# A change to a kernel

A Trainium2 kernel in raw Bass. Each change is traced through the code before it is run; then its result is given, and at the end why.

## The inputs

From the reference program:

~~~python
kernel_name = 'mk_conv_preact_d2_conv_nhwc1024_r4_ba72b6'
~~~

The reference program's inputs, by name, type and shape:

~~~text
x: float32 [8, 16, 16, 256]
L0_conv_w_qkv0: float32 [256, 768]
L0_conv_w_out0: float32 [256, 256]
L0_conv_w_qkv1: float32 [256, 768]
L0_conv_w_out1: float32 [256, 256]
L1_conv_Wq: float32 [256, 256]
L1_conv_bq: float32 [256]
L1_conv_Wk: float32 [256, 256]
L1_conv_bk: float32 [256]
L1_conv_Wv: float32 [256, 256]
L1_conv_bv: float32 [256]
L1_conv_Wo: float32 [256, 256]
L1_conv_bo: float32 [256]
L1_conv_sigma: float32 [1]
~~~

## The kernel

This version passes the check below. Parts that the changes do not touch are left out, as marked.

~~~python
import concourse.bass as bass
from concourse import mybir
from contextlib import ExitStack
FP32 = mybir.dt.float32
FP32R = mybir.dt.float32r
INT32 = mybir.dt.int32
ALU = mybir.AluOpType
ACT = mybir.ActivationFunctionType
AX = mybir.AxisListType
BATCHES, SIDE, DIM = 8, 16, 256
TOKENS = SIDE * SIDE
P = 128
TT = TOKENS // P
CC = DIM // P
# ... lines 15 to 17 left out
QUAD = 32
QUADS = P // QUAD
# ... lines 20 to 29 left out
GROUPS = TOKENS // QUAD
TURN = 2 * FOUR + QUAD
AHEAD, AGAIN = "ahead", "again"
ONLY_X, ONLY_X1, BOTH = slice(0, 1), slice(1, 2), slice(0, 2)
def tile_of(n):
    return 1 - n // TT, n % TT
def build(nc, x, w_qkv0, w_out0, w_qkv1, w_out1, wq, bq, wk, bk, wv, bv, wo, bo, sigma, out):
    with ExitStack() as ctx:
# ... lines 38 to 73 left out
        ident = sb("ident", [P, P])
# ... lines 75 to 83 left out
        x_blocks = sb("x_blocks", [P, CC, GROUPS, QUAD])
# ... lines 85 to 125 left out
        y_out = sb("y_out", [P, CC, GROUPS, QUAD])
        bias_col = sb("bias_col", [P, CC])
        move_gate = sb("move_gate", [P, 1])
        near_banks = [ctx.enter_context(nc.psum_tensor(f"bank{i}", [P, 512], FP32)) for i in range(2)]
        tiled = ctx.enter_context(nc.psum_tensor("tiled", [P, 2, 2, 512], FP32))
        far_banks = [ctx.enter_context(nc.psum_tensor(f"bank{i}", [P, 512], FP32)) for i in (6, 7)]
        bank = near_banks + [tiled[:, axis, half, :] for axis in range(2) for half in range(2)] + far_banks
        first_bank, stat_bank = [bank[0], bank[3]], bank[1]
        proj_bank, q_bank, y_bank = [bank[1], bank[0], bank[6], bank[3]], [bank[4], bank[5]], bank[2]
        t_bank, vp_banks, s_bank, at_bank, pv_bank = bank[1], [bank[0], bank[6]], bank[7], bank[7], bank[7]
        fold_bank, column_bank = bank[7], bank[6]
        last_y_bank, last_row_bank = [bank[2], bank[4]], bank[3]
        last_t_bank, last_vp_banks = [bank[0], bank[2]], [bank[6], bank[7]]
        last_s_bank, last_at_bank, last_pv_bank = [bank[3], bank[0]], [bank[2], bank[6]], [bank[7], bank[3]]
        t_last, at_last, y_last, x1b_last = x_in, q[:, 0, :, :], q[:, 1, :, :], k_v[:, 0, 0, :, :]
        vp_last = x_blocks[:, :, :, :].rearrange("p c g a -> p c (g a)")
        xt_first = attn
        x_loaded, x_half_loaded, stored = sem("x_loaded"), sem("x_half_loaded"), sem("stored")
        w_loaded = [sem(f"w_loaded{i}") for i in range(2)]
        qk_loaded, first_half_ready = sem("qk_loaded"), sem("first_half_ready")
        wout_loaded, l1_loaded, bias_loaded = sem("wout_loaded"), sem("l1_loaded"), sem("bias_loaded")
        iota_done, const_step, consts_ready = sem("iota_done"), sem("const_step"), sem("consts_ready")
        blank_ready = sem("blank_ready")
        head_ready = sem("head_ready")
        w_hi_done, w_split = sem("w_hi_done"), sem("w_split")
        fold_ready, fold_hi_done, fold_split = sem("fold_ready"), sem("fold_hi_done"), sem("fold_split")
        wot_ready, wot_done, bias_step = sem("wot_ready"), sem("wot_done"), sem("bias_step")
        r_split = sem("r_split")
        xt_ready, x_flipped, x_moved, y_flipped = sem("xt_ready"), sem("x_flipped"), sem("x_moved"), sem("y_flipped")
        blocks_loaded, last_row_ready = sem("blocks_loaded"), sem("last_row_ready")
        norm_step, stat_in, stat_sum = sem("norm_step"), sem("stat_in"), sem("stat_sum")
        var_ready, rstd_ready, coef_ready = sem("var_ready"), sem("rstd_ready"), sem("coef_ready")
        xn_ready = [sem(f"xn_ready{k}") for k in range(2)]
        xn_hi_done = [sem(f"xn_hi_done{k}") for k in range(2)]
        xn_split = [sem(f"xn_split{k}") for k in range(2)]
        turned = sem("turned")
        kv_proj, kv_taken = sem("kv_proj"), sem("kv_taken")
        v_cleared, v_placed = sem("v_cleared"), [sem(f"v_placed{axis}") for axis in range(2)]
        q_proj, q_taken = sem("q_proj"), sem("q_taken")
        pe_waited = sem("pe_waited")
        kv_ready, o_ready = sem("kv_ready"), sem("o_ready")
        kv_masked, kv_masked_act = sem("kv_masked"), sem("kv_masked_act")
        o_flipped = sem("o_flipped")
        o_hi_done, o_lo_done = sem("o_hi_done"), sem("o_lo_done")
        y_ready, x1_ready, x1b_ready = sem("y_ready"), sem("x1_ready"), sem("x1b_ready")
        t_ready, t_hi_done, t_lo_done = sem("t_ready"), sem("t_hi_done"), sem("t_lo_done")
        row_done = sem("row_done")
        vp_ready, vp_hi_done, vp_lo_done = sem("vp_ready"), sem("vp_hi_done"), sem("vp_lo_done")
        s_ready, logits_done, max_ready = sem("s_ready"), sem("logits_done"), sem("max_ready")
        exp_done, sums_inverted = sem("exp_done"), sem("sums_inverted")
        soft_step, attn_ready = sem("soft_step"), sem("attn_ready")
        at_ready, at_hi_done, at_lo_done = sem("at_ready"), sem("at_hi_done"), sem("at_lo_done")
        pv_ready, out_ready = sem("pv_ready"), sem("out_ready")
        last_o_taken = sem("last_o_taken")
        x1_half, last_norm, last_hi, last_split = sem("x1_half"), sem("last_norm"), sem("last_hi"), sem("last_split")
        last_t_ready, last_t_taken, last_v_taken = sem("last_t_ready"), sem("last_t_taken"), sem("last_v_taken")
        last_logits, last_max, last_exp, last_inverse = sem("last_logits"), sem("last_max"), sem("last_exp"), sem("last_inverse")
        last_scaled, last_weights_ready = sem("last_scaled"), sem("last_weights_ready")
        last_at_ready, last_at_taken, last_pv_ready, last_y_ready = (sem("last_at_ready"), sem("last_at_taken"),
                                                                     sem("last_pv_ready"), sem("last_y_ready"))
        x_dram = x.rearrange("b h w d -> b (h w) d")
# ... lines 187 to 199 stand in the diff
            def store_y(b):
                sp.wait_ge(y_flipped, b + 2)
                for g in range(QUADS):
                    sp.dma_start(blocks_of(out_dram, b)[g], y_out[g * QUAD:(g + 1) * QUAD, :, :, :]).then_inc(stored, 16)
            sp.dma_start(x_in[:, 0, :], x_dram[0, 0:P, :]).then_inc(x_loaded, 16)
            sp.dma_start(wl1[:, 0, :, :], wq.rearrange("(c p) n -> p c n", p=P)).then_inc(qk_loaded, 16)
            for axis, w in ((1, w_qkv1), (0, w_qkv0)):
                sp.dma_start(wqkv_in[:, axis, 0, :], w[0:P, :]).then_inc(w_loaded[axis], 16)
            sp.dma_start(wl1[:, 2, :, :], wo.rearrange("(c p) n -> p c n", p=P)).then_inc(l1_loaded, 16)
            for i, vector in enumerate((bq, bv)):
                sp.dma_start(bias_in[:, i, :], vector.rearrange("(c p) -> p c", p=P), allow_slow_non_contiguous=True).then_inc(bias_loaded, 16)
            sp.dma_start(wk_in[:, :, DIM], bk.rearrange("(c p) -> p c", p=P), allow_slow_non_contiguous=True).then_inc(bias_loaded, 16)
            sp.dma_start(sig[:, :], sigma.rearrange("(a n) -> a n", a=1).partition_broadcast(P)).then_inc(bias_loaded, 16)
            load_x(0)
            sp.dma_start(bo_row[:, :], bo.rearrange("(a n) -> a n", a=1).partition_broadcast(P)).then_inc(bias_loaded, 16)
            for axis, w in ((1, w_out1), (0, w_out0)):
                for j in range(QUADS):
                    four = j if axis == 0 else j ^ 1
                    sp.dma_start(wout_in[j * QUAD:(j + 1) * QUAD, axis, :, :],
                                 w[four * FOUR:(four + 1) * FOUR, :].rearrange("(a p) n -> p a n", a=2)).then_inc(wout_loaded, 16)
            def place_v(b, axis, sequences=range(SEQS)):
                sp.wait_ge(kv_taken, TILES * b + TT * (2 - axis))
                for s in sequences:
                    tokens = slice(s * SIDE, (s + 1) * SIDE)
                    sp.dma_start(v_wide[tokens, axis, :, s % NEAR, :], k_v[tokens, axis, :, 1, :]).then_inc(v_placed[axis], 16)
            def next_x(b, source):
                sp.wait_ge(x_flipped, b)
                load_x(source)
            def batch(b, has_two, x_ahead):
                place_v(b + 1, 1)
                place_v(b + 1, 0)
                if has_two:
                    store_y(b - 2)
                if x_ahead:
                    next_x(b + 3, LAST if x_ahead == AGAIN else b + 3)
            next_x(1, 1)
            sp.wait_ge(v_cleared, 1)
            place_v(0, 1, range(NEAR, SEQS))
            sp.wait_ge(v_cleared, 2)
            place_v(0, 0, range(SEQS - FEW))
            next_x(2, 2)
            batch(0, False, AHEAD)
            batch(1, False, AHEAD)
            with sp.Fori(2, BATCHES - 3) as b:
                batch(b, True, AHEAD)
# ... lines 245 to 254 stand in the diff
            pool.iota(iota_row[:, :], [[0, 1]], base=0, channel_multiplier=1).then_inc(iota_done, 1)
            for i, pattern in ((0, [[1, 256]]), (3, [[1, 32], [0, 8]]), (1, [[1, 16], [0, 16]]), (2, [[0, 16], [1, 16]])):
                pool.iota(iota_j[:, i, :], pattern, base=0, channel_multiplier=0).then_inc(iota_done, 1)
            def turn(b):
                if not (isinstance(b, int) and b == 0):
                    pool.wait_ge(q_proj, 2 * b)
                pool.wait_ge(xn_hi_done[0], b)
                pool.tensor_tensor(xn_lo[0][:, :, :], xn[0][:, :, :], xn_hi[0][:, :, :].bitcast(FP32), ALU.subtract).then_inc(xn_split[0], 1)
                for c in range(CC):
                    pool.tensor_tensor(xt_lo[:, c, :].rearrange("p (w h) -> p w h", w=SIDE), by_axis(xn[0][:, c, :], 0),
                                       by_axis(xn_hi[0][:, c, :].bitcast(FP32), 0), ALU.subtract)
                for c in range(CC):
                    last = pool.tensor_copy(xt_hi[:, c, :].rearrange("p (w h) -> p w h", w=SIDE), by_axis(xn_hi[0][:, c, :], 0))
                last.then_inc(turned, 1)
            def inverse_root(n, ks):
                pool.wait_ge(var_ready, n + 1)
                pool.tensor_tensor(rstd[:, ks, :], var_eps[:, ks, :], minus_half[:, ks, :], ALU.pow).then_inc(rstd_ready, 1)
            pool.memset(minus_half[:, :, :], -0.5).then_inc(iota_done, 1)
            def clear(axis):
                for t in range(TT):
                    for n in range(0, NEAR, 2):
                        last = pool.memset(v_wide[:, axis, t, n:n + 2, :], 0.0)
                last.then_inc(v_cleared, 1)
            pool.wait_ge(consts_ready, 1)
            clear(1)
            pool.wait_ge(iota_done, 6)
            inverse_root(0, ONLY_X)
            clear(0)
            def batch(b, has_prev):
                turn(b + 1)
                if has_prev:
                    add_bias(b - 1)
                    weights(b - 1)
                else:
                    pool.wait_ge(bias_step, 6)
                pool.wait_ge(x_flipped, b + 3)
                pool.wait_ge(x1_ready, b + 1)
                pool.tensor_tensor(move_gate[:, :], minus_half[:, 0, 0:1], minus_half[:, 0, 0:1], ALU.add)
                pool.tensor_copy(res[0][:, :, :], res[1][:, :, :]).then_inc(x_moved, 1)
                pool.wait_ge(x_moved, 2 * b + 1)
                pool.tensor_tensor(move_gate[:, :], minus_half[:, 0, 0:1], minus_half[:, 0, 0:1], ALU.add)
# ... lines 296 to 318 left out
            inverse_root(LAST + 2, ONLY_X1)
        @block.scalar
        def _(act):
# ... lines 322 to 363 left out
            def split_o(b, axis):
                act.wait_ge(o_flipped, 4 * b + 4 - axis)
                for p in range(CC):
                    last = act.activation(by_axis(o_hi[:, axis, p, :], axis), flipped(axis, p), ACT.Copy)
                last.then_inc(o_hi_done, 1)
# ... lines 369 to 382 left out
            def high_values(b, t):
                act.wait_ge(vp_ready, TT * b + t + 1)
                act.activation(vp_hi[:, t, :], vp_banks[t][:, 0:DIM], ACT.Copy).then_inc(vp_hi_done, 1)
            def batch(b, has_prev):
# ... lines 387 to 391 left out
                split_o(b, 1)
                split_o(b, 0)
# ... lines 394 to 425 left out
            def high_out():
                act.wait_ge(wout_loaded, 2 * QUADS * 16)
# ... lines 428 to 449 left out
                act.dma_start(v_wide[tokens, 0, :, s % NEAR, :], k_v[tokens, 0, :, 1, :]).then_inc(v_placed[0], 16)
            act.wait_ge(consts_ready, 2)
            take_q(0, 0, DIM ** -0.5)
            take_q(0, 1, DIM ** -0.5)
            mask_first(1)
            normalise(0, 1)
            mask_first(0).then_inc(kv_masked_act, 1)
            high_out()
            batch(0, False)
            with act.Fori(1, LAST) as b:
                batch(b, True)
            mask_kv(LAST)
            high_t(LAST - 1)
            high_values(LAST - 1, 0)
            high_values(LAST - 1, 1)
            split_o(LAST, 1)
            act.wait_ge(o_flipped, 4 * BATCHES)
            act.activation(by_axis(o_last[:, 0, :], 0), flipped(0, 0), ACT.Copy).then_inc(last_o_taken, 1)
            exponentials(LAST - 1, 0)
            exponentials(LAST - 1, 1)
            act.wait_ge(sums_inverted, LAST)
            for t in range(TT):
                last = act.activation(attn[:, t, :], exp_col[:, t, :], ACT.Copy, scale=inv_sum[:, 1, t:t + 1])
            last.then_inc(soft_step, 1)
            act.wait_ge(coef_ready, LAST + 3)
            act.wait_ge(xn_split[1], LAST)
            act.activation(xn[1][:, 0, :], x1[:, 0, :], ACT.Identity, bias=nbias[:, 1, 0:1], scale=rstd[:, 1, 0:1]
                           ).then_inc(last_norm, 1)
            act.wait_ge(last_norm, 1)
            act.activation(xn_hi[1][:, 0, :], xn[1][:, 0, :], ACT.Copy).then_inc(last_hi, 1)
            split_attn(LAST - 1, bank[4])
            act.wait_ge(last_t_ready, 1)
            act.activation(t_last[:, 0, :], last_t_bank[0][:, 0:TOKENS], ACT.Identity, bias=c1[:, 0:1]).then_inc(last_t_taken, 1)
            for t in range(TT):
                act.wait_ge(vp_ready, TT * LAST + t + 1)
                act.activation(vp_last[:, t, :], last_vp_banks[t][:, 0:DIM], ACT.Copy).then_inc(last_v_taken, 1)
            for t in range(TT):
                act.wait_ge(last_max, t + 1)
                act.activation(exp_row[:, t, :], log_row[:, t, :], ACT.Exp, bias=neg_max[:, 0, t:t + 1], accum_out=exp_sum[:, 0, t:t + 1])
                act.activation(exp_col[:, t, :], log_col[:, t, :], ACT.Exp, bias=neg_max[:, 1, t:t + 1], accum_out=exp_sum[:, 1, t:t + 1]
                               ).then_inc(last_exp, 1)
# ... lines 491 to 496 stand in the diff
            def const(inst):
                inst.then_inc(const_step, 1)
                steps[0] += 1
                dve.wait_ge(const_step, steps[0])
            dve.memset(scratch[:, 1, 0:P], 0.0).then_inc(blank_ready, 1)
            for c in range(CC):
                dve.memset(y_turned[:, c, 0:P], 0.0).then_inc(stored, STORE)
            dve.memset(y_turned[:, :, P:TOKENS], 0.0).then_inc(out_ready, 1)
            dve.wait_ge(iota_done, 1)
            for i, (shift_by, keep) in enumerate(((0, 0x7f), (4, 0x7f), (0, 15), (3, 0x7f))):
                dve.tensor_scalar(part_i[:, i:i + 1], iota_row[:, :], shift_by, keep, ALU.logical_shift_right, ALU.bitwise_and)
            const(dve.tensor_scalar(head_i[:, :], iota_row[:, :], 4, 3, ALU.logical_shift_right, ALU.bitwise_and))
            dve.tensor_copy(pi[:, :], part_i[:, :])
            dve.wait_ge(iota_done, 3)
            dve.tensor_copy(ji[:, 0, :], iota_j[:, 0, :])
            const(dve.tensor_copy(ji[:, 3, :], iota_j[:, 3, :]))
            dve.tensor_scalar(ident[:, :], ji[:, 0, 0:P], pi[:, 0:1], None, ALU.is_equal)
            dve.tensor_scalar(group_avg[:, :], ji[:, 3, 0:P], pi[:, 3:4], 1.0 / GROUP, ALU.is_equal, ALU.mult).then_inc(consts_ready, 1)
            def flip_x(b, dst):
                dve.wait_ge(blocks_loaded, STORE * (b + 1))
                if dst is x_new and not (isinstance(b, int) and b == 2):
                    dve.wait_ge(x_moved, 2 * (b - 2))
                dve.transpose(dst[:, :, :].rearrange("p c n -> p (c n)"), x_blocks[:, :, :, :].rearrange("p c g a -> p (c g a)")
                              ).then_inc(x_flipped, 1)
            def flip_y(b):
                dve.wait_ge(out_ready, b + 2)
                dve.wait_ge(stored, STORE * (b + 2))
                dve.transpose(y_out[:, :, :, :].rearrange("p c g a -> p (c g a)"), y_turned[:, :, :].rearrange("p c n -> p (c n)")
                              ).then_inc(y_flipped, 1)
            def moments_of(k, src):
                for c in range(CC):
                    last = dve.bn_stats(moments[:, k, c, :], src[c])
                return last
            def statistics(n, ks, last):
                last.then_inc(norm_step, 1)
                dve.wait_ge(norm_step, 4 * n + 1)
                dve.memset(gate[:, :], 0.0)
                for k in range(ks.start, ks.stop):
                    for c in range(CC):
                        last = dve.bn_aggr(mv[:, k, c, :], moments[:, k, c, :])
                last.then_inc(stat_in, 1)
            def spread(n, ks):
                cols = slice(ks.start * CC, ks.stop * CC)
                dve.wait_ge(stat_sum, 2 * n + 1)
                dve.tensor_copy(gmean[:, ks, :].rearrange("p k c -> p (k c)"), stat_bank[:, cols]).then_inc(norm_step, 1)
                dve.wait_ge(norm_step, 4 * n + 2)
                dve.tensor_tensor(shift[:, 0, ks, :], mv[:, ks, :, 0], gmean[:, ks, :], ALU.subtract).then_inc(norm_step, 1)
                dve.wait_ge(norm_step, 4 * n + 3)
                dve.tensor_tensor(shift[:, 1, ks, :], shift[:, 0, ks, :], shift[:, 0, ks, :], ALU.mult).then_inc(norm_step, 1)
                dve.wait_ge(norm_step, 4 * n + 4)
                dve.tensor_tensor(shift[:, 0, ks, :], shift[:, 1, ks, :], mv[:, ks, :, 1], ALU.add).then_inc(stat_in, 1)
# ... lines 548 to 577 left out
            def flip_o(axis, t):
                dve.transpose(o_turned[:, axis, t * QUADS:(t + 1) * QUADS, 0:2 * FOUR],
                              tiled[:, axis, t, :].rearrange("p (g k) -> p g k", k=2 * FOUR)).then_inc(o_flipped, 1)
            def flip_outputs(b):
                dve.wait_ge(o_ready, TT * b + 1)
                flip_o(1, 0)
                flip_o(0, 0)
                dve.wait_ge(o_ready, TT * b + 2)
                flip_o(1, 1)
                flip_o(0, 1)
            def flipped(axis, p):
                return o_turned[:, axis, :, :].rearrange("p g k -> p (g k)").rearrange("p (s k) -> p s k", s=SIDE)[:, :, p * PAIR:p * PAIR + SIDE]
            def split_o(b, axis):
                dve.wait_ge(o_hi_done, 2 * b + 2 - axis)
                for p in range(CC):
                    last = dve.tensor_tensor(by_axis(o_lo[:, axis, p, :], axis), flipped(axis, p),
                                             by_axis(o_hi[:, axis, p, :].bitcast(FP32), axis), ALU.subtract)
                last.then_inc(o_lo_done, 1)
            def logits(b, t):
                dve.wait_ge(row_done, TT * (b + 1))
                dve.wait_ge(s_ready, TT * (b + 1))
                dve.scalar_tensor_tensor(log_row[:, t, :], s_bank[:, t * TOKENS + t * P:t * TOKENS + (t + 1) * P],
                                         row_term[:, t:t + 1], row_mask[:, :], ALU.add, ALU.add)
                dve.scalar_tensor_tensor(log_col[:, t, :], s_bank[:, t * TOKENS:(t + 1) * TOKENS],
                                         row_term[:, t:t + 1], col_mask[:, t, :], ALU.add, ALU.add).then_inc(logits_done, 1)
            def maxima(b):
                dve.wait_ge(logits_done, TT * (b + 1))
                dve.tensor_reduce(neg_max[:, 0, :], log_row[:, :, :], AX.X, ALU.max, negate=True)
                dve.tensor_reduce(neg_max[:, 1, :], log_col[:, :, :], AX.X, ALU.max, negate=True).then_inc(max_ready, 1)
            def split_attn(b, src=at_bank):
                dve.wait_ge(at_hi_done, b + 1)
                dve.tensor_tensor(at_lo[:, :, :, :].rearrange("p j i q -> p (j i q)"), src[:, :],
                                  at_hi[:, :, :, :].rearrange("p j i q -> p (j i q)").bitcast(FP32), ALU.subtract).then_inc(at_lo_done, 1)
            def final_sum(b, src=pv_bank):
                dve.wait_ge(pv_ready, b + 1)
                dve.wait_ge(x1b_ready, b + 1)
                dve.tensor_tensor(y_turned[:, :, :].rearrange("p c n -> p (c n)"), src[:, :],
                                  x1b[:, :, :].rearrange("p c n -> p (c n)"), ALU.add).then_inc(out_ready, 1)
            def invert_sums(b):
                dve.wait_ge(exp_done, TT * (b + 1))
                dve.reciprocal(inv_sum[:, :, :], exp_sum[:, :, :]).then_inc(sums_inverted, 1)
            def low_t(b):
                dve.wait_ge(t_hi_done, b + 1)
                for c in range(CC):
                    last = dve.scalar_tensor_tensor(t_lo[:, c, :], t_bank[:, c * TOKENS:(c + 1) * TOKENS], c1[:, c:c + 1],
# ... lines 623 to 630 stand in the diff
                if has_prev:
                    split_x(b + 1)
                    low_t(b - 1)
                    low_values(b - 1, 0)
                    low_values(b - 1, 1)
                flip_outputs(b)
                if has_prev:
                    logits(b - 1, 0)
                    logits(b - 1, 1)
                else:
                    low_out()
                split_o(b, 1)
                if has_prev:
                    maxima(b - 1)
                split_o(b, 0)
                if has_prev:
                    flip_y(b - 2)
                flip_x(b + 2, x_new)
                if has_prev:
                    invert_sums(b - 1)
                else:
                    make_mask(2)
                dve.wait_ge(x_flipped, b + 3)
                moments_of(0, [x_new[:, c, :] for c in range(CC)])
                dve.wait_ge(y_ready, b + 1)
                dve.wait_ge(x1b_ready, b)
                if has_prev:
                    dve.wait_ge(x_moved, 2 * b)
                dve.tensor_tensor(x1[:, :, :].rearrange("p c n -> p (c n)"), y_bank[:, :],
                                  res[0][:, :, :].rearrange("p c n -> p (c n)"), ALU.add).then_inc(x1_ready, 1)
                dve.wait_ge(x1_ready, b + 1)
                statistics(b + 2, BOTH, moments_of(1, [x1[:, c, :] for c in range(CC)]))
                spread(b + 2, BOTH)
                if has_prev:
                    split_attn(b - 1)
                variance(b + 2, BOTH)
                coefficients(b + 2, BOTH)
                split_x1(b)
                if not has_prev:
                    low_values_weights()
                mask_kv(b + 1)
# ... lines 672 to 690 left out
            def take_columns():
                dve.wait_ge(fold_ready, 2)
                dve.tensor_copy(s0[:, :], column_bank[:, DIM:DIM + 1]).then_inc(bias_step, 1)
                const(dve.tensor_tensor(scratch[:, :, 0:P], column_bank[:, 0:DIM].rearrange("p (c n) -> p c n", c=CC),
                                        ident[:, :].unsqueeze(1).broadcast_to([P, CC, P]), ALU.mult))
                const(dve.tensor_reduce(c1[:, :], scratch[:, :, 0:P], AX.X, ALU.add))
                const(dve.tensor_tensor(scratch[:, :, 0:P], fold_bank[:, DIM:2 * DIM].rearrange("p (c n) -> p c n", c=CC),
                                        ident[:, :].unsqueeze(1).broadcast_to([P, CC, P]), ALU.mult))
                dve.tensor_reduce(r_col[:, :], scratch[:, :, 0:P], AX.X, ALU.add).then_inc(bias_step, 1)
                const(dve.tensor_tensor(bias_out[:, :], fold_bank[:, 0:DIM], bo_row[:, :], ALU.add))
                const(dve.tensor_tensor(scratch[:, :, 0:P], bias_out[:, :].rearrange("p (c n) -> p c n", c=CC),
                                        ident[:, :].unsqueeze(1).broadcast_to([P, CC, P]), ALU.mult))
# ... lines 703 to 720 left out
            spread(0, ONLY_X)
# ... lines 722 to 731 left out
            dve.wait_ge(first_half_ready, 1)
            dve.wait_ge(xn_ready[0], 1)
            for c in (1, 0):
                last = dve.tensor_copy(xt_first[:, c, :].rearrange("p (w h) -> p w h", w=SIDE), by_axis(xn[0][:, c, :], 0))
            last.then_inc(turned, 1)
            low_qkv(1)
            low_qkv(0)
            flip_x(0, res[0])
            low_g()
            dve.wait_ge(bias_loaded, 5 * 16)
            dve.memset(scratch[:, 0, 0:P], 1.0).then_inc(bias_step, 1)
            dve.wait_ge(bias_step, 1)
            for c in range(CC):
                dve.tensor_scalar(bk_rep[:, c, :], scratch[:, 0, 0:P], wk_in[:, c, DIM:DIM + 1], None, ALU.mult)
                dve.tensor_scalar(bq_rep[:, c, :], scratch[:, 0, 0:P], bias_in[:, 0, c:c + 1], None, ALU.mult)
                last = dve.tensor_scalar(bv2_rep[:, c, :], scratch[:, 0, 0:P], bias_in[:, 1, c:c + 1], 2.0, ALU.mult, ALU.mult)
            last.then_inc(bias_step, 1)
            dve.wait_ge(bias_step, 2)
            const(dve.tensor_tensor(neg_gw[:, :], sig[:, :], sig[:, :], ALU.mult))
            const(dve.tensor_scalar(neg_gw[:, :], neg_gw[:, :], -2.0, None, ALU.mult))
            dve.reciprocal(neg_gw[:, :], neg_gw[:, :])
            for t in range(TT):
                last = dve.tensor_scalar(hcol[:, t:t + 1], pi[:, 1:2], float(t * SIDE // TT), None, ALU.add)
            const(last)
            masks = [(row_mask[:, :], P, 2, pi[:, 2:3], 1, pi[:, 1:2])]
            masks += [(col_mask[:, t, :], TOKENS, 1, hcol[:, t:t + 1], 2, pi[:, 2:3]) for t in range(TT)]
            make_mask(0)
            take_wo()
            make_mask(1)
            flip_x(1, res[1])
            dve.wait_ge(x_flipped, 2)
            statistics(1, ONLY_X, moments_of(0, [res[1][:, c, :] for c in range(CC)]))
            spread(1, ONLY_X)
            mask_first(1, 0)
            variance(1, ONLY_X)
            mask_first(1, 1)
            coefficients(1, ONLY_X)
            mask_first(0, 0)
            mask_first(0, 1).then_inc(kv_masked, 1)
            split_x(1)
            take_columns()
            batch(0, False)
# ... lines 774 to 789 stand in the diff
                dve.wait_ge(y_ready, LAST + c + 1)
                dve.tensor_tensor(x1[:, c, :], last_y_bank[c][:, 0:TOKENS], res[0][:, c, :], ALU.add).then_inc(done, 1)
# ... lines 792 to 799 stand in the diff
                own = attn[:, t, t * P:(t + 1) * P]
                last = dve.scalar_tensor_tensor(own, exp_row[:, t, :], inv_sum[:, 0, t:t + 1], own, ALU.mult, ALU.add)
            last.then_inc(attn_ready, 1)
            coefficients(LAST + 2, ONLY_X1)
            dve.wait_ge(coef_ready, LAST + 3)
            dve.tensor_scalar(xn[1][:, 1, :], x1[:, 1, :], rstd[:, 1, 1:2], nbias[:, 1, 1:2],
                              ALU.mult, ALU.add).then_inc(last_split, 1)
            dve.wait_ge(last_split, 1)
            dve.tensor_copy(xn_hi[1][:, 1, :], xn[1][:, 1, :]).then_inc(last_split, 1)
            dve.wait_ge(last_split, 2)
            dve.tensor_tensor(xn_lo[1][:, 1, :], xn[1][:, 1, :], xn_hi[1][:, 1, :].bitcast(FP32), ALU.subtract).then_inc(last_split, 1)
            dve.wait_ge(last_hi, 1)
            dve.tensor_tensor(xn_lo[1][:, 0, :], xn[1][:, 0, :], xn_hi[1][:, 0, :].bitcast(FP32), ALU.subtract).then_inc(last_split, 1)
            split_attn(LAST - 1, bank[4])
            dve.wait_ge(last_row_ready, 1)
            dve.tensor_tensor(x1b_last[:, :, :], last_row_bank[:, :].rearrange("p (t d) -> p t d", t=TT),
# ... lines 816 to 823 stand in the diff
                dve.scalar_tensor_tensor(log_row[:, t, :], last_s_bank[t][:, t * P:(t + 1) * P], row_term[:, t:t + 1], row_mask[:, :],
                                         ALU.add, ALU.add).then_inc(last_logits, 1)
                dve.scalar_tensor_tensor(log_col[:, t, :], last_s_bank[t][:, 0:TOKENS], row_term[:, t:t + 1], col_mask[:, t, :],
                                         ALU.add, ALU.add).then_inc(last_logits, 1)
                dve.wait_ge(last_logits, 2 * t + 1)
                dve.tensor_reduce(neg_max[:, 0, t:t + 1], log_row[:, t, :], AX.X, ALU.max, negate=True)
                dve.wait_ge(last_logits, 2 * t + 2)
                dve.tensor_reduce(neg_max[:, 1, t:t + 1], log_col[:, t, :], AX.X, ALU.max, negate=True).then_inc(last_max, 1)
            for t in range(TT):
                dve.wait_ge(last_exp, t + 1)
                dve.reciprocal(inv_sum[:, :, t], exp_sum[:, :, t]).then_inc(last_inverse, 1)
                dve.wait_ge(last_inverse, t + 1)
                dve.tensor_scalar(attn[:, t, :], exp_col[:, t, :], inv_sum[:, 1, t:t + 1], None, ALU.mult).then_inc(last_scaled, 1)
                dve.wait_ge(last_scaled, t + 1)
                own = attn[:, t, t * P:(t + 1) * P]
                dve.scalar_tensor_tensor(own, exp_row[:, t, :], inv_sum[:, 0, t:t + 1], own, ALU.mult, ALU.add).then_inc(last_weights_ready, 1)
            final_sum(LAST - 1, bank[5])
            flip_y(LAST - 1)
            dve.wait_ge(x1b_ready, BATCHES)
            for t in range(TT):
                dve.wait_ge(last_pv_ready, t + 1)
                dve.tensor_tensor(y_last[:, t, :], last_pv_bank[t][:, 0:DIM], x1b_last[:, t, :], ALU.add).then_inc(last_y_ready, 1)
        @block.tensor
        def _(pe):
            def product(dst, pairs, first=True, final=True):
                passes = [(a, b) for (a_hi, a_lo), (b_hi, b_lo) in pairs
                          for a, b in ((a_hi, b_hi), (a_hi, b_lo), (a_lo, b_hi))]
                for i, (a, b) in enumerate(passes):
                    last = pe.matmul(dst, a, b, start=(first and i == 0), stop=(final and i == len(passes) - 1))
                return last
            def transpose_tokens(src, dst):
                for c in range(CC):
                    for t in range(TT):
                        last = pe.transpose(dst[:, c * TOKENS + t * P:c * TOKENS + (t + 1) * P],
                                            src[:, t, c * P:(c + 1) * P], ident[:, :])
                return last
            def group_mean(n, ks):
                pe.wait_ge(stat_in, 2 * n + 1)
                pe.matmul(stat_bank[:, ks.start * CC:ks.stop * CC], group_avg[:, :], mv[:, ks, :, 0].rearrange("p k c -> p (k c)"),
                          start=True, stop=True).then_inc(stat_sum, 1)
            def group_variance(n, ks):
                pe.wait_ge(stat_in, 2 * n + 2)
                pe.matmul(stat_bank[:, (2 + ks.start) * CC:(2 + ks.stop) * CC], group_avg[:, :],
                          shift[:, 0, ks, :].rearrange("p k c -> p (k c)"), start=True, stop=True).then_inc(stat_sum, 1)
            def keep_busy(count, source=ident, dst=bank[5]):
                for i in range(count):
                    pe.matmul(dst[:, (i % 4) * P:(i % 4 + 1) * P], source[:, 0:P], source[:, 0:P], start=True, stop=True)
# ... lines 871 to 923 left out
            def queries(b):
# ... lines 925 to 927 left out
                for t in range(TT):
                    for quad in range(QUADS):
                        tokens = slice(t * P + quad * QUAD, t * P + (quad + 1) * QUAD)
                        near = 2 * (quad % 2)
                        for axis in range(2):
                            for c in range(CC):
                                for r in range(HALVES):
                                    rows, j = slice(FOUR * r, FOUR * (r + 1)), 2 * c + (r if axis == 0 else 1 - r)
                                    last = pe.matmul(tiled[j * QUAD:(j + 1) * QUAD, axis, t, quad * P:(quad + 1) * P],
# ... lines 937 to 962 left out
            def project_values(b, t):
# ... lines 964 to 966 left out
                product(vp_banks[t][:, 0:WIDE],
                        [((xn_hi[1][:, c, t * P:(t + 1) * P], xn_lo[1][:, c, t * P:(t + 1) * P]),
                          (wvo_hi[:, c, :], wvo_lo[:, c, :])) for c in range(CC)]).then_inc(vp_ready, 1)
# ... lines 970 to 974 left out
            def transpose_weights(b, dst=at_bank):
                pe.wait_ge(attn_ready, b + 1)
                for j in range(TT):
                    for i in range(TT):
                        last = pe.transpose(dst[:, (j * TT + i) * P:(j * TT + i + 1) * P],
                                            attn[:, i, j * P:(j + 1) * P], ident[:, :])
# ... lines 981 to 990 left out
            def transpose_wo():
                pe.wait_ge(l1_loaded, 2 * 16)
                pe.wait_ge(fold_split, 1)
                for e in range(CC):
                    for o in range(CC):
                        last = pe.transpose(fold_bank[:, e * DIM + o * P:e * DIM + (o + 1) * P], wl1[:, 2, o, e * P:(e + 1) * P], ident[:, :])
# ... lines 997 to 1055 left out
            def transpose_first():
                pe.wait_ge(consts_ready, 1)
                for t in range(TT):
                    pe.wait_ge((x_loaded, x_half_loaded)[t], 16)
                    for c in range(CC):
                        last = pe.transpose(first_bank[c][:, c * TOKENS + t * P:c * TOKENS + (t + 1) * P],
                                            x_in[:, t, c * P:(c + 1) * P], ident[:, :])
# ... lines 1063 to 1071 left out
                    pe.wait_ge(xn_ready[0], 1)
                    pe.wait_ge(first_half_ready, 1)
                if i == TT:
                    pe.wait_ge(w_loaded[0], 32)
                    pe.wait_ge(turned, 1)
                plain(proj_bank[i][:, :], [(x_first[:, c, t * P:(t + 1) * P], wqkv_in[:, axis, c, DIM:3 * DIM]) for c in range(CC)]
                      ).then_inc(kv_proj, 1)
            def first_q(i):
                axis = 1 - i
                x_first = xt_first if axis == 0 else xn[0]
                for m in range(CC):
                    last = plain(q_bank[i][:, m * TOKENS:(m + 1) * TOKENS],
                                 [(wqkv_in[:, axis, c, m * P:(m + 1) * P], x_first[:, c, :]) for c in range(CC)])
                last.then_inc(q_proj, 1)
            pe.wait_ge(blank_ready, 1)
            keep_busy(5, scratch[:, 1, :])
            transpose_first()
            keep_busy(2)
            group_mean(0, ONLY_X)
            pe.wait_ge(qk_loaded, 2 * 16)
            fold_g(0, 0)
            fold_g(0, 1)
            group_variance(0, ONLY_X)
            fold_g(1, 0)
            fold_g(1, 1).then_inc(fold_ready, 1)
            keep_busy(3)
            for i in range(TILES):
                first_kv(i)
            transpose_wo()
            first_q(0)
            first_q(1)
            key_value(0, 1)
            group_mean(1, ONLY_X)
            fold_column()
            group_variance(1, ONLY_X)
            fold_keys()
            key_value(0, 0)
            fold_row()
            batch(0, False)
            with pe.Fori(1, LAST) as b:
                batch(b, True)
# ... lines 1113 to 1118 stand in the diff
                product(last_y_bank[m][:, 0:TOKENS], [((wout_hi[:, 1, p, cols], wout_lo[:, 1, p, cols]), (o_hi[:, 1, p, :], o_lo[:, 1, p, :]))
                                                      for p in range(CC)], final=False)
            pe.wait_ge(last_o_taken, 2)
            for m in range(CC):
                for c in range(CC):
                    last = pe.matmul(last_y_bank[m][:, 0:TOKENS], wout_in[:, 0, c, m * P:(m + 1) * P], o_last[:, c, :],
                                     start=False, stop=(c == CC - 1))
                last.then_inc(y_ready, 1)
            keep_busy(6)
            group_mean(LAST + 2, ONLY_X1)
            for t in range(TT):
                for c in range(CC):
                    last = pe.transpose(last_row_bank[:, t * DIM + c * P:t * DIM + (c + 1) * P], x1[:, c, t * P:(t + 1) * P], ident[:, :])
            last.then_inc(last_row_ready, 1)
            keep_busy(1)
            group_variance(LAST + 2, ONLY_X1)
            keep_busy(2)
            transpose_weights(LAST - 1, bank[4])
            keep_busy(3)
            pe.wait_ge(logits_done, TT * LAST)
            pe.wait_ge(last_split, 2)
            pe.wait_ge(last_hi, 1)
            for m in range(CC):
                dst, cols = last_t_bank[m][:, m * TOKENS:(m + 1) * TOKENS], slice(m * P, (m + 1) * P)
                pe.matmul(dst, g_hi[:, 1, cols], xn_hi[1][:, 1, :], start=True, stop=False)
                pe.matmul(dst, g_lo[:, 1, cols], xn_hi[1][:, 1, :], start=False, stop=False)
                pe.matmul(dst, g_hi[:, 0, cols], xn_hi[1][:, 0, :], start=False, stop=False)
                pe.matmul(dst, g_lo[:, 0, cols], xn_hi[1][:, 0, :], start=False, stop=False)
                if m == 0:
                    pe.wait_ge(last_split, 4)
                pe.matmul(dst, g_hi[:, 1, cols], xn_lo[1][:, 1, :], start=False, stop=False)
                pe.matmul(dst, g_hi[:, 0, cols], xn_lo[1][:, 0, :], start=False, stop=True).then_inc(last_t_ready, 1)
            def last_values(t):
                product(last_vp_banks[t][:, 0:WIDE],
                        [((xn_hi[1][:, c, t * P:(t + 1) * P], xn_lo[1][:, c, t * P:(t + 1) * P]),
                          (wvo_hi[:, c, :], wvo_lo[:, c, :])) for c in range(CC)]).then_inc(vp_ready, 1)
            def last_scores(t):
                pe.wait_ge(last_t_taken, 2)
                for c in range(CC):
                    last = pe.matmul(last_s_bank[t][:, 0:TOKENS], t_last[:, c, t * P:(t + 1) * P], xn[1][:, c, :],
                                     start=(c == 0), stop=(c == CC - 1))
# ... lines 1160 to 1163 left out
            weighted_values(LAST - 1, bank[5])
            for t in range(TT):
                pe.wait_ge(last_weights_ready, t + 1)
                if t == 1:
                    pe.wait_ge(last_v_taken, TT)
                for j in range(TT):
                    last = pe.transpose(last_at_bank[t][:, j * P:(j + 1) * P], attn[:, t, j * P:(j + 1) * P], ident[:, :])
                last.then_inc(last_at_ready, 1)
                pe.wait_ge(last_at_taken, t + 1)
                pe.wait_ge(last_v_taken, TT)
# ... lines 1174 to 1198 left out
~~~

## The check

Each version is built for the chip and then run in the instruction-level simulator with its race detector on. The run must end, and the outputs must be finite and agree with the reference within bounds. A version can fail by a data race, a semaphore race, a deadlock, NaN or inf, wrong values, a read of memory that it has not written, or a refusal by the build. The simulator fills memory that was never written with NaN and refuses most reads of bytes that still belong to an earlier tile.

## Change 1, to the kernel above

~~~diff
--- before.py
+++ after.py
@@ -187,13 +187,13 @@
         out_dram = out.rearrange("b h w d -> b (h w) d")
         def by_axis(ap, axis):
             return ap.rearrange("p (h w) -> p w h", h=SIDE) if axis == 0 else ap.rearrange("p (h w) -> p h w", h=SIDE)
+        def blocks_of(ap, b):
+            return ap[bass.ds(b, 1), :, :].rearrange("z (t l) (c g a) -> g l c (z t) a", l=QUAD, c=CC, a=QUAD)
         LAST = BATCHES - 1
         STORE = 16 * QUADS
         block = ctx.enter_context(nc.Block())
         @block.sync
         def _(sp):
-            def blocks_of(ap, b):
-                return ap[bass.ds(b, 1), :, :].rearrange("z (t l) (c g a) -> g l c (z t) a", l=QUAD, c=CC, a=QUAD)
             def load_x(b):
                 for g in range(QUADS):
                     sp.dma_start(x_blocks[g * QUAD:(g + 1) * QUAD, :, :, :], blocks_of(x_dram, b)[g]).then_inc(blocks_loaded, 16)
@@ -245,10 +245,11 @@
             batch(BATCHES - 3, True, AGAIN)
             batch(BATCHES - 2, True, None)
             store_y(LAST - 2)
-            store_y(LAST - 1)
-            for t in range(TT):
-                sp.wait_ge(last_y_ready, t + 1)
-                sp.dma_start(out_dram[LAST, t * P:(t + 1) * P, :], y_last[:, t, :]).then_inc(stored, 16)
+            sp.wait_ge(y_flipped, LAST + 1)
+            for g in range(QUADS // 2):
+                sp.dma_start(blocks_of(out_dram, LAST - 1)[g], y_out[g * QUAD:(g + 1) * QUAD, :, :, :]).then_inc(stored, 16)
+            sp.wait_ge(last_y_ready, TT)
+            sp.dma_start(out_dram[LAST, P:TOKENS, :], y_last[:, 1, :]).then_inc(stored, 16)
             sp.wait_ge(stored, STORE * (LAST + 2) + 16 * TT)
         @block.gpsimd
         def _(pool):
@@ -491,6 +492,11 @@
             for t in range(TT):
                 act.wait_ge(last_at_ready, t + 1)
                 act.activation(at_last[:, t, :], last_at_bank[t][:, 0:TOKENS], ACT.Copy).then_inc(last_at_taken, 1)
+            act.wait_ge(y_flipped, LAST + 1)
+            for g in range(QUADS // 2, QUADS):
+                act.dma_start(blocks_of(out_dram, LAST - 1)[g], y_out[g * QUAD:(g + 1) * QUAD, :, :, :]).then_inc(stored, 16)
+            act.wait_ge(last_y_ready, 1)
+            act.dma_start(out_dram[LAST, 0:P, :], y_last[:, 0, :]).then_inc(stored, 16)
         @block.vector
         def _(dve):
             steps = [0]
@@ -623,8 +629,12 @@
                                                     t_hi[:, c, :].bitcast(FP32), ALU.add, ALU.subtract)
                 last.then_inc(t_lo_done, 1)
             def low_values(b, t):
+                row_terms(b, t)
+                value_lows(b, t)
+            def row_terms(b, t):
                 dve.wait_ge(vp_hi_done, TT * b + t + 1)
                 dve.tensor_scalar(row_term[:, t:t + 1], vp_banks[t][:, DIM:DIM + 1], s0[:, :], None, ALU.add).then_inc(row_done, 1)
+            def value_lows(b, t):
                 dve.tensor_tensor(vp_lo[:, t, :], vp_banks[t][:, 0:DIM], vp_hi[:, t, :].bitcast(FP32), ALU.subtract
                                   ).then_inc(vp_lo_done, 1)
             def batch(b, has_prev):
@@ -774,16 +784,15 @@
             with dve.Fori(1, LAST) as b:
                 batch(b, True)
             low_t(LAST - 1)
-            low_values(LAST - 1, 0)
-            low_values(LAST - 1, 1)
             flip_outputs(LAST)
+            split_o(LAST, 1)
             dve.wait_ge(o_flipped, 4 * BATCHES)
             dve.tensor_copy(by_axis(o_last[:, 1, :], 0), flipped(0, 1)).then_inc(last_o_taken, 1)
-            split_o(LAST, 1)
+            for t in range(TT):
+                row_terms(LAST - 1, t)
             logits(LAST - 1, 0)
             logits(LAST - 1, 1)
             maxima(LAST - 1)
-            flip_y(LAST - 2)
             dve.wait_ge(x1b_ready, LAST)
             dve.wait_ge(x_moved, 2 * LAST)
             for c, done in ((0, x1_half), (1, x1_ready)):
@@ -792,8 +801,10 @@
                 dve.wait_ge(done, 1 if c == 0 else BATCHES)
                 last = dve.bn_stats(moments[:, 1, c, :], x1[:, c, :])
             statistics(LAST + 2, ONLY_X1, last)
+            value_lows(LAST - 1, 0)
+            spread(LAST + 2, ONLY_X1)
             invert_sums(LAST - 1)
-            spread(LAST + 2, ONLY_X1)
+            value_lows(LAST - 1, 1)
             variance(LAST + 2, ONLY_X1)
             dve.wait_ge(soft_step, LAST)
             for t in range(TT):
@@ -816,8 +827,9 @@
                               bias_out[:, :].unsqueeze(1).broadcast_to([P, TT, DIM]), ALU.add).then_inc(x1b_ready, 1)
             dve.wait_ge(last_t_ready, 2)
             dve.tensor_scalar(t_last[:, 1, :], last_t_bank[1][:, TOKENS:2 * TOKENS], c1[:, 1:2], None, ALU.add).then_inc(last_t_taken, 1)
+            flip_y(LAST - 2)
             for t in range(TT):
-                dve.wait_ge(last_v_taken, t + 1)
+                dve.wait_ge(vp_ready, TT * LAST + t + 1)
                 dve.tensor_scalar(row_term[:, t:t + 1], last_vp_banks[t][:, DIM:DIM + 1], s0[:, :], None, ALU.add).then_inc(row_done, 1)
                 dve.wait_ge(row_done, TT * LAST + t + 1)
                 dve.wait_ge(s_ready, TT * LAST + t + 1)
@@ -1113,6 +1125,7 @@
             queries(LAST)
             scores(LAST - 1, 0)
             scores(LAST - 1, 1)
+            keep_busy(5, ident, bank[1])
             pe.wait_ge(o_lo_done, 2 * LAST + 1)
             for m in range(CC):
                 cols = slice(m * P, (m + 1) * P)
~~~

### Trace

1. The hunks, in order.
   - `blocks_of` moves out of the sync block.
   - SP's tail stores groups 0 and 1 of batch LAST-1 and `y_last[:, 1]`.
   - ACT's tail gains groups 2 and 3 and `y_last[:, 0]`, on `stored`.
   - `low_values` is split into `row_terms` and `value_lows`.
   - In DVE's tail, `split_o(LAST, 1)` goes before the `o_last` copy. `row_terms` comes after it, and the `value_lows` calls come later around `spread`. `flip_y(LAST - 2)` moves behind `t_last`.
   - The last `row_term` wait changes from `last_v_taken` to `vp_ready`.
   - PE gains `keep_busy(5, ident, bank[1])`.

2. `blocks_of`: the function uses only its arguments and constants. It is now defined before both engine functions, so SP and ACT both find the name. The access patterns are the same as before, with SBUF partitions 64:96 and 96:128 on ACT's queue. The DMA skill page allows plain copies from ACT.

3. Does the `stored` total still close? LAST is 7 and STORE is 64.
   - The two memsets give 128, batches 0 to 5 give 384, batch 6 gives 2*16 on SP plus 2*16 on ACT, and `y_last` gives 16 + 16. The sum is 608.
   - The wait is 64*9 + 32 = 608, which is every increment, so mixed completion order cannot satisfy it early.
   - The earlier wait, in `flip_y(6)`, is 64*8 = 512 = 128 + 384. The batch 6 stores need `y_flipped` 8, which that same flip produces, so no later increment can fill it.

4. Do ACT's new DMAs read finished data? `flip_y(-1)` through `flip_y(6)` make 8 flips, and ACT waits `y_flipped` for LAST + 1 = 8. `y_last[:, 0]` is guarded by `last_y_ready` 1. SP waits for TT before reading half 1. Both are covered.

5. Can the ACT waits cause a cycle? They come after the last `at_last` activation. DVE reaches `flip_y(6)` after `final_sum(LAST - 1, bank[5])`, which needs PE's weighted values. `last_y_ready` needs `last_at_taken`, which ACT has already issued. `flip_y(6)` needs `store_y(5)`, which needs `y_flipped` 7 from the moved `flip_y(5)`. That flip stands before `flip_y(6)` on DVE, so there is no cycle.

6. Is `y_turned` overwritten before the moved `flip_y(LAST - 2)` reads it? Its next writer is `final_sum(LAST - 1)`, later in the same DVE stream, and `y_out` is protected by the `stored` wait of 64*7. `final_sum` comes behind DVE's own waits for `row_done`, which its `tensor_scalar` instructions after the flip raise. It is safe in the printed order.

7. Is `o_turned` ready for the earlier `split_o(LAST, 1)`?
   - Flips run (1,0), (0,0), (1,1), (0,1).
   - ACT waits `o_flipped` 4*7+3 = 31, so both axis 1 flips are complete before `o_hi_done` reaches 15, which DVE waits for.
   - The copy of `flipped(0, 1)` keeps its wait for 32.
   - PE sees `o_lo_done` 15 and then writes banks 2 and 4. DVE's FIFO puts all four flips ahead of that increment.

8. `row_terms(6, t)` waits `vp_hi_done` 13 and 14, from ACT's `high_values` calls that precede its `split_o`. `row_done` reaches 14 and `logits` waits for TT*7 = 14, which matches.

9. Do the delayed `value_lows` still find their banks? They read banks 0 and 6.
   - The printed PE tail writes 1, 2, 4, 5, 3, 1 and 4. It reaches bank 0 only with `last_t_bank[0]`, after `last_split` 2.
   - DVE raises `last_split` after both `value_lows`. Bank 6 as `last_vp_banks[0]` comes later again.
   - `vp_hi_done` was waited on by the preceding `row_terms`. `vp_lo` was last read for batch 5, whose `pv_ready` DVE's `final_sum` waits on. The place of that call is in left-out lines.

10. Does `invert_sums` after `spread` make a cycle? `spread` needs PE's `group_mean`, which waits `stat_in` from the preceding `statistics`. ACT issues its exponentials before it waits `sums_inverted`. PE waits for `attn_ready` only after `group_variance`. No cycle appears.

11. `keep_busy(5, ident, bank[1])`: who else touches bank 1?
    - It is `t_bank` and `stat_bank`. `low_t(6)` and ACT's `high_t(6)` read it, and the preceding `scores(6, ...)` consumes `t_hi` and `t_lo`. The wait lines of `scores` are left out, but those operands require them.
    - The next readers are `spread` and the variance, after PE rewrites columns 2:4 and 6:8.
    - Bank 5 would have met the flips, while bank 1 does not. The operands are the same shapes as other `keep_busy` calls.

12. The changed wait on the last row term. ACT does:
    `act.wait_ge(vp_ready, TT * LAST + t + 1)` then `act.activation(vp_last[:, t, :], last_vp_banks[t][:, 0:DIM], ACT.Copy)`.
    DVE now does:
    `dve.wait_ge(vp_ready, TT * LAST + t + 1)` then `dve.tensor_scalar(row_term[:, t:t + 1], last_vp_banks[t][:, DIM:DIM + 1], ...)`.
    - For t = 0 both wait for 15 and read bank 6. For t = 1 both wait for 16 and read bank 7.
    - All 128 partitions are read by each, so every quadrant is shared.
    - Before the change DVE waited `last_v_taken` t + 1, raised by ACT's own read, so the two were serial. Is any other order left between them?

13. Before this point DVE passes `last_t_ready` 2 and `flip_y(LAST - 2)`. ACT passes its `last_t_taken` activation. Neither is ordered with the other's read of bank 6. The following waits, `row_done` and `s_ready`, stand after the DVE read. At t = 1 `s_ready` comes from PE, and PE's `last_v_taken` waits stand only later, near the transposes. Nothing separates the readers.

14. Does read against read matter? The columns are disjoint and no bytes change. But the Trainium skill's PSUM page says ScalarE and VectorE on one bank and quadrant at once raise `PSUM_COLLISION`, two reads included, with wrong data returned. ACT's 256-element read is long enough for DVE's one-column read to fall inside it, as both start at the same semaphore value. The printed code elsewhere keeps such pairs serial through `vp_hi_done`, `t_hi_done` and `at_hi_done`.

15. Later overwrites are safe. PE writes bank 6 and bank 7 again only after `last_weights_ready`, behind the DVE read, and `last_v_taken` TT, behind the ACT read. No write race follows from the new wait.

16. Weighing: counts, deadlock and data flow all close, and the values are right if the reads do not collide. The one open place is the unordered ACT and DVE access to banks 6 and 7 after `vp_ready`. A detector that covers bank conflicts between readers should report it. One that compares only bytes with a write among them would let it through, which leaves real doubt. The forecast is a PSUM bank conflict at the last row term.

Verdict before the run: it fails with a data race (chance of passing: 40 in 100).

### Result

The version failed with a data race.

~~~text
PsumBankConflict: PSUM bank conflict (core 0): Activation READ(bank6) and the earlier DVE READ(bank6) both use PSUM bank 6, partitions 0-31, and nothing orders them: the earlier instruction is DVE instruction #447 and engine Activation is only synchronized with DVE instructions through #442.
Prior Instruction I-1027 : DVE TensorScalarPtr wait:S[vp_ready]>=15 out=[dt.float32@row_term_set:[[2, 128], [1, 1]]] in=[dt.float32@bank6_set+256:[[512, 128], [1, 1]], dt.float32@s0_set:[[1, 128], [1, 1]]] op0=AluOpType.add reverse0=False op1=AluOpType.bypass reverse1=False apply_transpose=False is_tensor_scalar_addr=False is_scalar_tensor_tensor=False is_tensor_tensor_scan=False negate_second_output=False  update:S[row_done]++1
Current Instruction I-590 : ACT Activation wait:S[vp_ready]>=15 out=[dt.float32@x_blocks_set:[[512, 128], [1, 256]]] in=[dt.float32@bank6_set:[[512, 128], [1, 256]], 0, 1, 0] func=ActivationFunctionType.Copy  update:S[last_v_taken]++1
~~~

## Trying a fix

Steps 12 to 14 found this fault: DVE #447 and ACT I-590 both start at `vp_ready` 15 and read bank6. A repair must order the two reads at each `t`; waiting for `last_v_taken` also covers bank 7, and only that wait line is restored.

~~~diff
--- before.py
+++ after.py
@@ -830,5 +830,5 @@
             flip_y(LAST - 2)
             for t in range(TT):
-                dve.wait_ge(vp_ready, TT * LAST + t + 1)
+                dve.wait_ge(last_v_taken, t + 1)
                 dve.tensor_scalar(row_term[:, t:t + 1], last_vp_banks[t][:, DIM:DIM + 1], s0[:, :], None, ALU.add).then_inc(row_done, 1)
                 dve.wait_ge(row_done, TT * LAST + t + 1)
~~~

ACT raises `last_v_taken` on completing each read, so DVE's reads of banks 6 and 7 follow it, and PE's `vp_ready` with it. ACT's two copies need no later DVE step, so no cycle arises, and no count changes. The remaining risk is a second fault behind the first: the delayed `value_lows`, the moved `flip_y(LAST - 2)`, or `keep_busy` on bank 1, whose ordering rests partly on left-out waits. Chance of passing: 88 in 100.

The patched version passed the check.

The run confirms that the order on `last_v_taken` clears the reported conflict and that no second fault shows in the simulator; the patched version was not run on a chip. The patch cures the fault. It gives up the earlier start of the last `row_term` reads, one line of the change. Activation could wait for `row_done` before its copies instead, which no run tested. The bank 7 pair was not tested alone.

## Why change 1 failed

The rule is that two engines may not use one PSUM bank and quadrant at once, reads and disjoint columns included; the Trainium skill's PSUM page states it. Before the change, `dve.wait_ge(last_v_taken, t + 1)` kept the readers apart, because Activation's own read raises that semaphore. On a chip that PSUM page reports an error status and wrong data for colliding reads, so overlapping reads would do harm; this kernel on a chip is not run.

The trace in hindsight. Steps 12 to 14 decided it, and they hold. Step 11 is incomplete in one point: it names only `t_bank` and `stat_bank` for bank 1, but bank 1 is also `proj_bank[0]`; no fault was reported there. Step 9's list of the banks that PE's tail writes is incomplete too: it leaves out `queries(LAST)` on banks 2 to 5 and `scores` on bank 7 before the new `keep_busy`, the write of `group_mean` to bank 1 before bank 3 and the repeated `keep_busy` writes to bank 5. None of these touches bank 0 or 6, so its conclusion stands. The result settles step 16's doubt, since the checker does report a conflict between two reads. Step 13's bank 7 pair stays unconfirmed, as the failing run stopped at bank 6. Step 11 inferred the waits of `scores` from its operands, and step 9 left the place of the batch 5 `final_sum` to lines not printed; the patched version keeps both places and passes in the simulator.

To carry over. When a wait on another engine's finished read is replaced by a wait on the producer, check whether the old wait also kept two readers of one PSUM bank and quadrant apart, even where their columns are disjoint.
